# A change to a kernel

A Trainium2 kernel in raw Bass for eight cores. Each change is traced through the code before it is run; then its result is given, and at the end why.

## The inputs

From the reference program:

~~~python
kernel_name = 'mk_seq_postln_d2_jaxref_r8_812db2'
~~~

The reference program's inputs, by name, type and shape, before any split over the cores:

~~~text
L0_attn_x: float32 [4, 512, 512]
L0_attn_wq: float32 [512, 4096]
L0_attn_wk: float32 [512, 1024]
L0_attn_wv: float32 [512, 1024]
L0_attn_wo: float32 [4096, 512]
L0_ffn_w12: float32 [1024, 512]
L0_ffn_b12: float32 [1024]
L0_ffn_w3: float32 [512, 512]
L0_ffn_b3: float32 [512]
L1_attn_w_attn: float32 [512, 1536]
L1_attn_b_attn: float32 [1536]
L1_attn_w_proj: float32 [512, 512]
L1_attn_b_proj: float32 [512]
L1_ffn_w12: float32 [1024, 512]
L1_ffn_b12: float32 [1024]
L1_ffn_w3: float32 [512, 512]
L1_ffn_b3: float32 [512]
~~~

## The kernel

This version passes the check below. Parts that the changes do not touch are left out, as marked.

~~~python
import numpy as np
import concourse.bass as bass
from concourse import mybir
from contextlib import ExitStack
P = 128
CORES = 8
BATCH, SEQ, HID = 4, 512, 512
SHARE = CORES // BATCH
TT = SEQ // P
HC = HID // P
GROUPS, QH, HD = 8, 4, 128
L0_SCALE = float(HD) ** -0.5
H1, D1 = 32, 16
CH = HID // P
HPC = P // D1
PAIRS = HPC // 2
PR = 2 * D1
PV = 64
GR = 4
# ... lines 20 to 37 left out
def build(nc, x, xT, weights, b12, b12_rows, battn, bias_rows, rope, mask0, rel, ident, headscale, out):
# ... lines 39 to 41 left out
    with ctx:
# ... lines 43 to 49 left out
        xn = sb("xn", [P, TT, HID])
# ... lines 51 to 54 left out
        v_hl = sb("v_hl", [P, 2, 2, TT, P], f32r)
        v1 = sb("v1", [P, TT, HID + PV - D1])
        pT_hl = sb("pT_hl", [P, 2, 2, 7 * P], f32r)
        aT_h = sb("aT_h", [P, 4, SEQ], f32r)
        aT_l = sb("aT_l", [P, 4, SEQ], f32r)
# ... lines 60 to 79 left out
        pT_h, pT_l = pT_hl[:, 0], pT_hl[:, 1]
# ... lines 81 to 93 left out
        k1 = ((aT_h[:, 0:2, OWN:SEQ], aT_l[:, 0:2, OWN:SEQ]),
              tuple(pT_all[:, a:a + SEQ].rearrange("p (a k) -> p a k", a=2) for a in (2048, 2048 + SEQ)))
        q1_h, q1_l = aT_h[:, 2:4, OWN:SEQ], aT_l[:, 2:4, OWN:SEQ]
        k_stack = tuple(b[:, :, :, :].rearrange("p l b k -> p (l b) k") for b in (k_hl, q_hl))
        q_stack = (v_hl[:, :, :, :, :].rearrange("p b l (e t) d -> p (b l) e (t d)", e=2),
                   pT_all[:, 0:2048].rearrange("p (r e q) -> p r e q", r=PAIRS, e=2))
        bank = [ctx.enter_context(nc.psum_tensor(f"bank{i}", [P, 512], f32)) for i in range(8)]
        A, S, T, O = bank[0:2], bank[2:4], bank[4:6], bank[6:8]
# ... lines 102 to 124 left out
        s_a_free = [sem(f"proj_bank_free{i}") for i in range(2)]
# ... lines 126 to 129 left out
        s_o = [sem(f"out_bank_full{i}") for i in range(2)]
        s_o_free = [sem(f"out_bank_free{i}") for i in range(2)]
# ... lines 132 to 144 left out
        s_pT = sem("pT_ready")
        s_aT_h = sem("aT_high_done")
        s_aT = sem("aT_ready")
# ... lines 148 to 194 left out
        HALF_TILES = ((0, 1), (2, 3))
        OWN_TILES = (0, 2)
        LN_TILES = (*HALF_TILES, *HALF_TILES, (0,), (2,), OWN_TILES)
        LN_DONE = (0, 2, 4, 6, 8, 9, 10)
        TRANSPOSES = ((0, (0, 1), 0), (1, (2, 3), 256), (2, (0, 1), 0), (3, (2, 3), 256))
        FFNS = ((1, 0, (0, 1)), (2, 256, (2, 3)))
# ... lines 201 to 203 left out
        XT_BANK, UP_BANK, GT_BANK, DOWN_BANK = ((PJ, O[0]), T), bank[1:3], ((PJ, bank[0]), T), O
        def after(eng, s, count):
            if count > 0:
                eng.wait_ge(s, count)
# ... lines 208 to 212 left out
        def split_parts(name, i):
            key, off = slot_of(name)
            half = LOADS[LOAD_NO[name]][2] // 2
            return key, slice(off + i * half, off + (i + 1) * half), stage[:, i, 0:half]
# ... lines 217 to 224 left out
        LAST_UNIT = UNITS - CU
# ... lines 226 to 228 left out
        def heads_of(u):
            if u >= LAST_UNIT + PAIRS:
                return [(LAST_HEAD + u - LAST_UNIT - PAIRS, 1, slice(0, YK))]
            if u >= LAST_UNIT:
                return [(LAST_HEAD + 2 * (u - LAST_UNIT) + e, 0, slice(e * XK, (e + 1) * XK)) for e in range(2)]
            H, j = 2 * (u // 3), u % 3
            if j == 1:
                return [(H + e, 0, slice(e * XK, (e + 1) * XK)) for e in range(2)]
            return [(H + j // 2, 1, slice(0, YK))]
        block = ctx.enter_context(nc.Block())
        @block.sync
        def _(sp):
            def load_half(name, i):
                m = LOAD_NO[name]
                cols = LOADS[m][2] // 2
                after(sp, s_split[i], m)
# ... lines 245 to 248 left out
            def load_bias(k, used):
                after(sp, s_biased, used)
                sp.dma_start(bias_t[:, :], bias_rows[k]).then_inc(s_bias, 16)
            def stack(c):
                def move(dst, src, r):
                    for i, part in enumerate(src):
                        to, rows = slice(PR * i, PR * (i + 1)), slice(PR * r, PR * (r + 1))
                        sp.dma_start(word(dst[to, r]), word(part[rows, :, :])).then_inc(s1_stack[c % 2][r], 16)
                k_h1, k_l1 = k1[c % 2]
                sp.wait_ge(s1_k, c + 1)
                after(sp, s1_s, CU * (c - 1))
                keys = k_stack[c % 2].rearrange("p r (a k) -> p r a k", a=2)
                ahead = 1 if c < 2 else PAIRS
                for r in range(ahead):
                    move(keys, (k_h1, k_l1, k_h1), r)
                sp.wait_ge(s1_q, 2 * c + 2)
                for r in range(PAIRS):
                    move(q_stack[c % 2], (q1_h, q1_h, q1_l), r)
                    if r + ahead < PAIRS:
                        move(keys, (k_h1, k_l1, k_h1), r + ahead)
# ... lines 269 to 277 left out
            for dst, src in ((cos_t, rope[0]), (sin_t, rope[1]), (mask_t, mask0)):
                sp.dma_start(dst, src).then_inc(s_rope, 16)
# ... lines 280 to 283 left out
            for dst, src in ((headscale_t[:, :, :], headscale), (battn_t[:, :], battn), (b12_t[:, :], b12)):
                sp.dma_start(dst, src).then_inc(s_const, 16)
# ... lines 286 to 309 left out
        def _(pool):
            highs = [0]
            def split(name):
                m = LOAD_NO[name]
                for i in range(2):
                    key, part, src = split_parts(name, i)
                    pool.wait_ge(s_stage[i], 16 * m + 16)
                    pool.sem_inc(s_seen["pool"], 1)
                    for a in range(part.start, part.stop, 256):
                        piece, raw = slice(a, a + 256), src[:, a - part.start:a - part.start + 256]
# ... lines 320 to 322 left out
                        last = nc.gpsimd.tensor_tensor(w_l[key][:, piece], raw, word(w_h[key][:, piece]), ALU.subtract)
# ... lines 324 to 334 left out
            for name, _, _ in LOADS[EARLY:LOAD_NO["query1"]]:
                if name[0] in "kqo" and name[-1] in "234567" and len(name) <= 3:
# ... lines 337 to 341 left out
                    else:
                        pool.wait_ge(s_o[1], 4 * g + 4)
                elif name in ("up0a", "up0b"):
                    pool.wait_ge(s_a[1], 3 * (LAST - (name == "up0a")) + 3)
                elif name == "down0":
                    pool.wait_ge(s_o[1], 4 * (LAST - 1) + 4)
                elif name == "key1":
                    pool.wait_ge(s_a[0], 3 * LAST + 2)
                elif name == "value1":
                    add_bias(0, 2, (0, 1))
                    pool.wait_ge(s_wo_last, TT)
# ... lines 353 to 362 left out
            pool.wait_ge(s1_vproj, TT)
# ... lines 364 to 370 left out
        def three(out_ap, ah, al, bh, bl, first=True, last=True, skip=False):
            nc.tensor.matmul(out_ap, ah, bh, start=first, stop=False, skip_group_check=skip)
            nc.tensor.matmul(out_ap, ah, bl, start=False, stop=False, skip_group_check=skip)
            return nc.tensor.matmul(out_ap, al, bh, start=False, stop=last, skip_group_check=skip)
        def project(out_ap, name, width, col, moving, each=None, chunks=range(HC)):
            key, off = slot_of(name)
            for c in chunks:
# ... lines 378 to 380 left out
                last = three(out_ap, w_h[key][:, a:a + P], w_l[key][:, a:a + P],
# ... lines 382 to 387 left out
        def down(out_ap, name, lo, chunks=range(4)):
            key, _ = slot_of(name)
            for c in chunks:
                last = three(out_ap, aT_h[:, c, lo:lo + P], aT_l[:, c, lo:lo + P],
                             w_h[key][:, c * 512:(c + 1) * 512], w_l[key][:, c * 512:(c + 1) * 512],
                             c == 0, c == 3)
            return last
        Q_BANK = ((1, 0), (1, 1), (0, 2), (1, 2))
        def k_bank(n):
            return O[1] if n == 1 else A[0]
        T_BLOCKS = [[(0, 0), (1, 0), (1, 1), (2, 1)], [(2, 2), (3, 2), (3, 3)]]
        @block.tensor
        def _(pe):
# ... lines 401 to 403 left out
            def transpose_x(ev):
                ln, tiles, _ = TRANSPOSES[ev]
                after(pe, s_xT, 2 * ev)
                for i, t in enumerate(tiles):
                    pe.wait_ge(s_ln, LN_DONE[ln] + i + 1)
                    for c in range(HC):
                        at = (c % 2) * 256 + i * P
                        last = nc.tensor.transpose(T[c // 2][:, at:at + P], xn[:, t, c * P:(c + 1) * P], ident_t[:, :])
# ... lines 412 to 417 left out
                return each
            def project_early(out_ap, name, width, moving, ev):
                w, _ = slot_of(name)
                for c in range(HC):
                    if c % 2 == 0:
                        pe.wait_ge(s_tr_h, 2 * ev + c // 2 + 1)
                    a = slice(c * width, c * width + P)
                    nc.tensor.matmul(out_ap, w_h[w][:, a], moving(xT_h, c), start=c == 0, stop=False)
                    nc.tensor.matmul(out_ap, w_l[w][:, a], moving(xT_h, c), start=False, stop=False)
                for c in range(HC):
                    xT_chunk(ev)(c)
                    nc.tensor.matmul(out_ap, w_h[w][:, c * width:c * width + P], moving(xT_l, c), start=False,
                                     stop=c == HC - 1)
            def l0_step(n):
                front, back = n < GROUPS, n > 0
                n1, p, pb = n - 1, n % 2, (n - 1) % 2
                def x_chunk(c):
                    pe.wait_ge(s_x0, c + 1)
                    pe.wait_ge(s_split[c // 2], 1)
                def q_chunk(c):
                    pe.wait_ge(s_split[c // 2], 2)
                def k(n):
                    if n > 0:
                        weights_ready(f"kv{n}")
                    if n != 1:
                        after(pe, s_a_free[0], 3 * n)
                    project(k_bank(n)[:, :], f"kv{n}", 256, 0, all_tokens, x_chunk if n == 0 else None).then_inc(s_a[0], 1)
                def v(n):
                    after(pe, s_a_free[0], 3 * n + (n != 1))
                    project(A[0][:, :], f"kv{n}", 256, P, all_tokens).then_inc(s_a[0], 1)
                def q(n, h):
                    if h == 0 and n > 0:
                        weights_ready(f"q{n}")
                    b, use = Q_BANK[h]
                    after(pe, s_a_free[b], 3 * n + use)
                    project(A[b][:, :], f"q{n}", 512, h * P, all_tokens, q_chunk if n == h == 0 else None) \
                        .then_inc(s_a[b], 1)
                def scores(h):
                    pe.wait_ge(s_q, 4 * n + h + 1)
                    if h == 0:
                        pe.wait_ge(s_k, n + 1)
                    for i in range(TT):
                        if i % 2 == 0:
                            after(pe, s_s_free[i // 2], 4 * n + h)
                        lo = P if i == 0 else 0
                        k0 = (i - 1) * P + lo
                        last = three(S[i // 2][:, (i % 2) * 256 + lo:(i % 2) * 256 + 256],
                                     q_h[:, h % 2, i * P:(i + 1) * P], q_l[:, h % 2, i * P:(i + 1) * P],
                                     k_h[:, p, k0:(i + 1) * P], k_l[:, p, k0:(i + 1) * P])
                        if i % 2 == 1:
                            last.then_inc(s_s[i // 2], 1)
                def transposes(n, h):
                    if n == 0 and h == 0:
                        pe.wait_ge(s_ident, 16)
                    pe.wait_ge(s_p, 4 * n + h + 1)
                    for b in range(2):
                        after(pe, s_t_free[b], (5 * n + h + (h > 0)) if b == 0 else (4 * n + h))
                        for k, (i, j) in enumerate(T_BLOCKS[b]):
                            c0 = (j - i + 1) * P
                            last = nc.tensor.transpose(T[b][:, k * P:(k + 1) * P],
                                                       probs[:, h % 2, i, c0:c0 + P], ident_t[:, :])
                        last.then_inc(s_t[b], 1)
                def v_transposes():
                    pe.wait_ge(s_vT, n + 1)
                    after(pe, s_t_free[0], 5 * n + 1)
                    for t in range(TT):
# ... lines 484 to 517 stand in the diff
                def wo_chunk(c):
                    if c == 0:
                        weights_ready(f"o{n1}")
                        for b in range(2):
                            pe.wait_ge(s_a_free[b], 3 * GROUPS)
                            pe.wait_ge(s_s_free[b], 4 * GROUPS)
                    for t in HALF_TILES[0]:
                        wo_last(t, (c,))
                if front and n != 1:
# ... lines 527 to 557 stand in the diff
                    scores(1)
                    if not back:
                        q(n, 3)
                    transposes(n, 0)
                    if not back:
                        k(1)
                if back and front:
                    wo_tile(1)
                if front:
                    if back:
                        q(n, 3)
                    v_transposes()
                    scores(2)
                    if not back:
                        q(1, 0)
                if back and front:
                    wo_tile(2)
                if front:
                    transposes(n, 1)
                if back and n < LAST:
                    wo_tile(3)
                if front:
                    scores(3)
# ... lines 581 to 587 stand in the diff
            def ffn_up(f, ms):
                needed, lo, _ = FFNS[f]
                def tokens(part, c):
                    return part[:, c, lo:lo + 256]
                for m in ms:
                    name = f"up0{'ab'[m // 2]}"
                    if f == 0 and m % 2 == 0:
                        weights_ready(name)
                    after(pe, s_g, 4 * (f - 1) + m + 1)
                    if m == 0:
                        project_early(bank[m][:, 0:256], name, 512, tokens, needed - 1)
                    else:
                        project(bank[m][:, 0:256], name, 512, (m % 2) * P, tokens)
                    project(bank[m][:, 256:512], name, 512, 256 + (m % 2) * P, tokens).then_inc(s_up, 1)
            def ffn_down(f, chunks):
                _, lo, _ = FFNS[f]
                if f == chunks[0] == 0:
                    weights_ready("down0")
                after(pe, s_added, f)
                for c in chunks:
                    pe.wait_ge(s_gT, 4 * f + c + 1)
                    for i in range(2):
                        last = down(O[i][:, :], "down0", lo + i * P, (c,))
                        if c == 3:
                            last.then_inc(s_down, 1)
            def l1_values(t):
                if t == 0:
                    weights_ready("value1")
                for c in range(HC):
                    if t == 0:
                        xT_chunk(2)(c)
                    last = three(bank[V_BANK[t]][:, :], xT_h[:, c, t * P:(t + 1) * P], xT_l[:, c, t * P:(t + 1) * P],
                                 w_h["o1"][:, c * 512:(c + 1) * 512], w_l["o1"][:, c * 512:(c + 1) * 512],
                                 c == 0, c == HC - 1)
                last.then_inc(s1_vproj, 1)
            def l1_first_keys(c, half):
                if c == 0 and half == 0:
                    weights_ready("key1")
                tokens = slice(half * 256, half * 256 + 256)
                last = project(K_BANK[c][:, tokens], "key1", 512, c * P, lambda part, k: part[:, k, tokens],
                               xT_chunk(3) if half else None)
                if half:
                    last.then_inc(s1_kproj, 1)
            def l1_keys(c, chunks):
                if chunks[0] == 0:
                    pe.wait_ge(s1_qraw, c)
                    after(pe, s1_aT, c - 2)
                last = project(K_BANK[c][:, :], "key1", 512, c * P, all_tokens, chunks=chunks)
                if chunks[-1] == HC - 1:
                    last.then_inc(s1_kproj, 1)
            def l1_queries(c, chunks):
                if chunks[0] == 0:
                    if c == 0:
                        weights_ready("query1")
                        pe.wait_ge(s1_v, 2)
                    elif c > 1:
                        pe.wait_ge(s1_k, c + 1)
                last = project(Q_BANK1[c][:, 0:OWN].rearrange("p (y a s) -> p y a s", y=2, a=2), "query1", 512, c * P,
                               own_tokens, chunks=chunks)
                if chunks[-1] == HC - 1:
                    last.then_inc(s1_qproj, 1)
            def l1_scores(u):
                c = u // CU
                r = heads_of(u)[0][0] % HPC // 2
                if u % 3 == 0 or LAST_UNIT <= u < LAST_UNIT + PAIRS:
                    pe.wait_ge(s1_stack[c % 2][r], 96 * (c // 2 + 1))
                if u == 0:
                    pe.wait_ge(s1_v, 1)
                after(pe, s1_masked, u - 2)
# ... lines 657 to 661 left out
            def l1_transposes(u):
                pe.wait_ge(s1_exp, u + 1)
                after(pe, s1_pT[u % 2], u // 2)
# ... lines 665 to 670 left out
            def l1_pv(u):
                pe.wait_ge(s1_pT[u % 2], u // 2 + 1)
                if u == 0:
                    pe.wait_ge(s1_v, TT)
                g = u // GU if u < LAST_UNIT else GROUPS1 - 2 + (u >= LAST_UNIT + PAIRS)
                if g == 0 or u == group_end(g - 1):
                    after(pe, s1_nat, g - 1)
                for H, which, cols in heads_of(u):
                    to = (which * GR + H % GR if u < LAST_UNIT else H % HPC) * PV
                    keys = 4 if which else 2
                    for j in range(keys):
                        at = cols.start + j * P
                        last = nc.tensor.matmul(O[g % 2][:, to:to + PV], pT1[:, u % 3, at:at + P],
                                                v1[:, j, H * D1:H * D1 + PV], start=j == 0, stop=j == keys - 1)
# ... lines 685 to 700 left out
            def l1_proj(i, chunks):
                for c in chunks:
# ... lines 703 to 710 left out
                    last = down(PROJ_BANK[i][:, :], "proj1", i * P, (c,))
# ... lines 712 to 725 left out
            def own_up(i, half, parts=(0, 1)):
# ... lines 727 to 731 left out
                after(pe, s2_add, (half + 1) * i)
                out_ap, tokens = UP_BANK[half][:, :], slice(i * P, (i + 1) * P)
                for c, part in [(c, part) for part in parts for c in range(HC)]:
                    weights = slice(c * 512, (c + 1) * 512)
# ... lines 736 to 752 left out
            def own_down(i, chunks):
# ... lines 754 to 756 left out
                for c in chunks:
                    if c % 2 == 0:
                        pe.wait_ge(s2_gT, 2 * i + c // 2 + 1)
                    last = down(DOWN_BANK[i][:, :], "down1", i * P, (c,))
# ... lines 761 to 805 left out
                        l1_proj(0, range(CH))
                if k >= 8 and c + 2 < CH:
                    l1_keys(c + 2, range(k - 8, k - 7))
            l1_pv(UNITS - 2)
            l1_pv(UNITS - 1)
            l1_proj(1, (0,))
            l1_last_out_transposes(1)
            own_transposes(0)
            l1_proj(1, range(1, CH))
            own_up(0, 0)
            own_up(0, 1, (0,))
            own_transposes(1)
            own_up(0, 1, (1,))
            own_up(1, 0)
            own_gated_transposes(0, 0)
            own_gated_transposes(0, 1)
            own_up(1, 1)
            own_down(0, range(2))
            own_gated_transposes(1, 0)
            own_down(0, range(2, HC))
            own_gated_transposes(1, 1)
            own_down(1, range(HC))
        @block.scalar
        def _(act):
            def copy(dst, src):
                return nc.scalar.activation(dst, src, ACT.Copy)
            def transpose_x(ev):
                lo = TRANSPOSES[ev][2]
                for b in range(2):
                    act.wait_ge(s_tr, 2 * ev + b + 1)
                    copy(xT_h[:, 2 * b:2 * b + 2, lo:lo + 256], T[b][:, :].rearrange("p (c s) -> p c s", c=2)) \
                        .then_inc(s_tr_h, 1)
            def l0_step(n):
                front, back = n < GROUPS, n > 0
                n1, p = n - 1, n % 2
                def swap(n, item):
                    b, use = (0, 0) if item == 0 else Q_BANK[item - 1]
                    sbuf = item % 2
                    sidx = (3 * n + item // 2) if sbuf == 0 else (2 * n + item // 2)
                    src = k_bank(n) if item == 0 else A[b]
                    act.wait_ge(s_a[b], 3 * n + use + 1)
                    after(act, s_swap_free[sbuf], sidx)
                    copy(work[0:64, sbuf, :], src[64:128, :])
                    copy(work[64:128, sbuf, :], src[0:64, :]).then_inc(s_swap[sbuf], 1)
                def high(n, item):
                    dst = k_h[:, n % 2, :] if item == 0 else q_h[:, (item - 1) % 2, :]
                    act.wait_ge(s_rot, 5 * n + item + 1)
                    copy(dst, work[:, 2 + item % 2, :]).then_inc(s_rot_h, 1)
                def v_copy():
                    act.wait_ge(s_a[0], 3 * n + 2)
                    copy(work[:, 4, :], A[0][:, :]).then_inc(s_vT, 1)
                    act.wait_ge(s_vT, n + 1)
                    act.sem_inc(s_a_free[0], 1)
                def exps(h):
                    for i in range(TT):
                        lo = P if i == 0 else 0
                        act.wait_ge(s_masked, 16 * n + 4 * h + i + 1)
                        col = (h % 2) * 4 + i
                        nc.scalar.activation(probs[:, h % 2, i, lo:256], probs[:, h % 2, i, lo:256], ACT.Exp,
                                             bias=negmax[:, col:col + 1], scale=-1.0,
                                             accum_out=sums[:, col:col + 1]).then_inc(s_exp, 1)
                def pT_high(n, h):
                    for b in range(2):
                        act.wait_ge(s_t[b], (5 * n + 1 + h + (h > 0)) if b == 0 else (4 * n + h + 1))
                        w = len(T_BLOCKS[b]) * P
                        copy(pT_h[:, h % 2, b * 512:b * 512 + w], T[b][:, 0:w]).then_inc(s_pT_h, 1)
# ... lines 872 to 898 stand in the diff
                    swap(n, 3)
                    high(n, 3)
                    pT_high(n, 0)
                    exps(1)
                    swap(n, 4)
                    v_high()
                    high(n, 4)
                    exps(2)
                    if n == 0:
                        swap(1, 0)
                    pT_high(n, 1)
                    exps(3)
                    if n == 0:
                        high(1, 0)
                    aT_high(n, 0)
                    pT_high(n, 2)
            def ffn_tanh(f, m):
                act.wait_ge(s_up, 4 * f + m + 1)
                after(act, s_g, 4 * f + m - 1)
                nc.scalar.activation(work[:, m % 2, 0:256], bank[m][:, 0:256], ACT.Tanh, scale=0.5,
                                     bias=hb12_t[:, m:m + 1]).then_inc(s_tanh, 1)
            def gated_high(f, m):
                lo = FFNS[f][1]
                act.wait_ge(s_g, 4 * f + m + 1)
                copy(aT_h[:, m, lo:lo + 256], work[:, 2 + m % 2, 0:256]).then_inc(s_g_h, 1)
            def gather_own(i):
                act.wait_ge(s_tr, 2 * (2 + i) + 2)
                t = OWN_TILES[i]
                copy(xn[64:P, t, :], xn[64:P, t + 1, :]).then_inc(s1_own, 1)
            def l1_k_high(c):
                for r in range(PAIRS):
                    after(act, s1_stack[c % 2][r], 96 * (c // 2))
                act.wait_ge(s1_kproj, c + 1)
                nc.scalar.activation(k1[c % 2][0], K_BANK[c][:, :].rearrange("p (a k) -> p a k", a=2), ACT.Identity,
                                     bias=battn_t[:, CH + c:CH + c + 1]).then_inc(s1_kh, 1)
            def l1_q_raw(c):
                act.wait_ge(s1_qproj, c + 1)
                after(act, s1_q, 2 * c)
                nc.scalar.activation(q_raw, Q_BANK1[c][:, 0:OWN], ACT.Identity,
                                     bias=battn_t[:, c:c + 1]).then_inc(s1_qraw, 1)
            def l1_q_high(c):
                for r in range(PAIRS):
                    after(act, s1_stack[(c - 1) % 2][r], 96 * ((c + 1) // 2))
                act.wait_ge(s1_qraw, c + 1)
                for e in range(2):
                    nc.scalar.activation(q1_h[:, e, :], q_raw, ACT.Copy, scale=headscale_t[:, c, e:e + 1]) \
                        .then_inc(s1_qh, 1)
            def l1_exp(u):
                act.wait_ge(s1_masked, u + 1)
                for H, which, cols in heads_of(u):
                    nm = (u % RING) * 2 + H % 2
                    pr = probs1[:, u % RING, cols]
                    last = nc.scalar.activation(pr, pr, ACT.Exp, bias=negmax[:, nm:nm + 1], scale=-1.0,
                                                accum_out=sums1[:, which, H:H + 1])
                last.then_inc(s1_exp, 1)
            def l1_pT(u):
                act.wait_ge(s1_t, u + 1)
                after(act, s1_pv, u - 2)
                copy(pT1[:, u % 3, :], T[0][:, :]).then_inc(s1_pT[0], 1)
            def l1_aT_high(c):
                act.wait_ge(s1_natT, c + 1)
                copy(aT_h[:, c, 0:OWN], PJ[:, OWN:2 * OWN]).then_inc(s1_aT_h, 1)
            def l1_last_aT_high(i):
                act.wait_ge(s1_natT, CH + i)
                copy(aT_h[:, CH - 1, i * P:(i + 1) * P], LAST_OUT_BANK[i][:, 0:P]).then_inc(s1_aT_h, 1)
            def own_xT_high(i):
                for b in range(2):
                    act.wait_ge(s2_tr, 2 * i + b + 1)
                    copy(xT_h[:, 2 * b:2 * b + 2, i * P:(i + 1) * P],
# ... lines 968 to 972 left out
            def own_gated_high(i, half):
                act.wait_ge(s2_gtr, 2 * i + half + 1)
                copy(aT_h[:, 2 * half:2 * half + 2, i * P:(i + 1) * P],
                     GT_BANK[i][half][:, 0:256].rearrange("p (c s) -> p c s", c=2)).then_inc(s2_g_h, 1)
            def first_weights_high(name, i):
                key, part, src = split_parts(name, i)
                act.wait_ge(s_stage[i], 16 * LOAD_NO[name] + 16)
                copy(w_h[key][:, part], src).then_inc(s_high0, 1)
            def x_high(c):
                act.wait_ge(s_xraw[c], 16)
                copy(xT_h[:, c, :], x_raw[:, c, :]).then_inc(s_x0_h, 1)
# ... lines 984 to 1045 left out
        def _(dve):
# ... lines 1047 to 1049 left out
                ins.then_inc(c_dve, 1)
                dve.wait_ge(c_dve, count[0])
            def low(dst, src, high):
                return nc.vector.tensor_tensor(dst, src, word(high), ALU.subtract)
            def transpose_x(ev):
                lo = TRANSPOSES[ev][2]
                for b in range(2):
                    dve.wait_ge(s_tr_h, 2 * ev + b + 1)
                    low(xT_l[:, 2 * b:2 * b + 2, lo:lo + 256], T[b][:, :].rearrange("p (c s) -> p c s", c=2),
                        xT_h[:, 2 * b:2 * b + 2, lo:lo + 256]).then_inc(s_xT, 1)
            def l0_step(n):
                front, back = n < GROUPS, n > 0
                n1, p = n - 1, n % 2
                def rotate(n, item):
                    b = 0 if item == 0 else Q_BANK[item - 1][0]
                    sbuf = item % 2
                    sidx = (3 * n + item // 2) if sbuf == 0 else (2 * n + item // 2)
                    rot = work[:, 2 + item % 2, :]
                    dve.wait_ge(s_swap[sbuf], sidx + 1)
                    src = k_bank(n) if item == 0 else A[b]
                    nc.vector.tensor_tensor(rot, src[:, :], cos_t, ALU.mult).then_inc(s_a_free[b], 1)
                    link(nc.vector.tensor_tensor(work[:, sbuf, :], work[:, sbuf, :], sin_t, ALU.mult))
                    nc.vector.tensor_tensor(rot, rot, work[:, sbuf, :], ALU.add).then_inc(s_rot, 1)
                    dve.wait_ge(s_rot, 5 * n + item + 1)
                    dve.sem_inc(s_swap_free[sbuf], 1)
                def rot_low(n, item):
                    dve.wait_ge(s_rot_h, 5 * n + item + 1)
                    rot = work[:, 2 + item % 2, :]
                    if item == 0:
                        low(k_l[:, n % 2, :], rot, k_h[:, n % 2, :]).then_inc(s_k, 1)
                    else:
                        q = (item - 1) % 2
                        low(q_l[:, q, :], rot, q_h[:, q, :]).then_inc(s_q, 1)
                def mask(h):
                    for i in range(TT):
                        lo = P if i == 0 else 0
                        col = (h % 2) * 4 + i
                        if i % 2 == 0:
                            dve.wait_ge(s_s[i // 2], 4 * n + h + 1)
                            dve.sem_inc(s_seen["dve"], 1)
                        nc.vector.tensor_tensor_reduce(
                            out=probs[:, h % 2, i, lo:256], in0=S[i // 2][:, (i % 2) * 256 + lo:(i % 2) * 256 + 256],
                            in1=mask_t[:, i % 2, lo:256], scale=-L0_SCALE, scalar=BIG, op0=ALU.add, op1=ALU.min,
                            accum_out=negmax[:, col:col + 1]).then_inc(s_masked, 1)
                        if i % 2 == 1:
                            dve.wait_ge(s_masked, 16 * n + 4 * h + i + 1)
                            dve.sem_inc(s_s_free[i // 2], 1)
                def normalise(h):
                    c0 = (h % 2) * 4
                    dve.wait_ge(s_exp, 16 * n + 4 * h + 4)
                    link(nc.vector.reciprocal(recips[:, c0:c0 + 4], sums[:, c0:c0 + 4]))
                    for i in range(TT):
                        lo = P if i == 0 else 0
                        pr = probs[:, h % 2, i, lo:256]
                        last = nc.vector.tensor_scalar(pr, pr, recips[:, c0 + i:c0 + i + 1], None, ALU.mult)
                    last.then_inc(s_p, 1)
                def pT_low(n, h):
                    for b in range(2):
                        w = len(T_BLOCKS[b]) * P
                        seg = slice(b * 512, b * 512 + w)
                        dve.wait_ge(s_pT_h, 8 * n + 2 * h + b + 1)
                        low(pT_l[:, h % 2, seg], T[b][:, 0:w], pT_h[:, h % 2, seg]).then_inc(s_t_free[b], 1)
                    dve.wait_ge(s_t_free[1], 4 * n + h + 1)
                    dve.sem_inc(s_pT, 1)
                def v_low():
                    dve.wait_ge(s_v_h, n + 1)
                    low(v_hl[:, p, 1, :, :], T[0][:, :].rearrange("p (t d) -> p t d", d=P),
# ... lines 1117 to 1127 stand in the diff
                    if n1 == LAST:
                        dve.wait_ge(s_wo_last, t + 1)
                        nc.vector.tensor_tensor(xn[:, t, :], bank[t][:, :], xn[:, t, :], ALU.add).then_inc(s_whole, 1)
                        return
                    dve.wait_ge(s_o[t % 2], 4 * n1 + 3 + t // 2)
                    nc.vector.tensor_tensor(xn[:, t, :], O[t % 2][:, :], xn[:, t, :], ALU.add) \
                        .then_inc(s_o_free[t % 2], 1)
# ... lines 1135 to 1154 stand in the diff
                    normalise(0)
                    rotate(n, 3)
                    mask(1)
                    rot_low(n, 3)
                    pT_low(n, 0)
                if back:
                    accumulate(0)
                if front:
                    normalise(1)
                if back:
                    accumulate(1)
                if front:
                    rotate(n, 4)
                    v_low()
                    rot_low(n, 4)
                    mask(2)
                    normalise(2)
                else:
                    dve.wait_ge(s_whole, 2)
                    layernorm(0)
                if back:
                    accumulate(2)
                if front:
                    pT_low(n, 1)
                if back and n != LAST:
                    accumulate(3)
                if front:
                    mask(3)
                if n == LAST:
                    accumulate(3)
                if n == 0:
                    rotate(1, 0)
                if front:
                    normalise(3)
                    if n == 0:
                        rot_low(1, 0)
                    aT_low(n, 0)
                    pT_low(n, 2)
            def ln_tile_stats(k, t):
                link(nc.vector.bn_stats(stats[:, k, :], xn[:, t, :]))
                link(nc.vector.bn_aggr(meanvar[:, k, :], stats[:, k, :]))
            def ln_stats(ln):
                for i, t in enumerate(LN_TILES[ln]):
                    ln_tile_stats(ln_slot(ln, i), t)
            def ln_slot(ln, i):
                return OWN_TILES.index(LN_TILES[ln][i]) if len(LN_TILES[ln]) == 1 else i
            def ln_rsqrt(ln, steps):
                cols = slice(ln_slot(ln, 0), ln_slot(ln, 0) + len(LN_TILES[ln]))
                var, y, z = (newton[:, k, cols] for k in range(3))
                for step in steps:
                    if step == 0:
                        link(nc.vector.tensor_scalar(var, meanvar[:, cols, 1], EPS, None, ALU.add))
                        link(nc.vector.tensor_scalar(y.bitcast(i32), var.bitcast(i32), 1, None, ALU.logical_shift_right))
                        link(nc.vector.tensor_scalar(y.bitcast(i32), y.bitcast(i32), -1.0, RSQRT_MAGIC, ALU.mult, ALU.add))
                    else:
                        link(nc.vector.tensor_tensor(z, y, y, ALU.mult))
                        link(nc.vector.scalar_tensor_tensor(z, z, -0.5, var, ALU.mult, ALU.mult))
                        link(nc.vector.scalar_tensor_tensor(y, z, 1.5, y, ALU.add, ALU.mult))
            def ln_apply(ln):
                for i, t in enumerate(LN_TILES[ln]):
                    k = ln_slot(ln, i)
                    nc.vector.tensor_scalar(xn[:, t, :], xn[:, t, :], meanvar[:, k, 0:1], newton[:, 1, k:k + 1],
                                            ALU.subtract, ALU.mult).then_inc(s_ln, 1)
            def layernorm(ln):
                ln_stats(ln)
                ln_rsqrt(ln, range(4))
                ln_apply(ln)
# ... lines 1222 to 1228 left out
            def gated_low(f, m):
                lo = FFNS[f][1]
                dve.wait_ge(s_g_h, 4 * f + m + 1)
                low(aT_l[:, m, lo:lo + 256], work[:, 2 + m % 2, 0:256], aT_h[:, m, lo:lo + 256]).then_inc(s_gT, 1)
            def ffn_residual(f):
                _, _, tiles = FFNS[f]
                dve.wait_ge(s_biased, 2 * f + 2)
                for i, t in enumerate(tiles):
                    dve.wait_ge(s_down, 2 * f + i + 1)
                    last = nc.vector.tensor_tensor(xn[:, t, :], O[i][:, :], xn[:, t, :], ALU.add)
# ... lines 1239 to 1255 left out
            def l1_mask(u):
                after(dve, s1_t, u - RING + 1)
                dve.wait_ge(s1_s, u + 1)
                dve.sem_inc(s_seen["dve"], 1)
# ... lines 1260 to 1266 left out
            def l1_pT(u):
                dve.wait_ge(s1_t, u + 1)
                after(dve, s1_pv, u - 2)
                nc.vector.tensor_copy(pT1[:, u % 3, :], T[1][:, :]).then_inc(s1_pT[1], 1)
            def l1_normalise(g):
                if g < GROUPS1 - 2:
                    which, per, heads = slice(0, 2), GR, slice(g * GR, (g + 1) * GR)
                else:
                    i = g - (GROUPS1 - 2)
                    which, per, heads = slice(i, i + 1), HPC, slice(LAST_HEAD, H1)
# ... lines 1277 to 1280 left out
                nc.vector.tensor_tensor(
                    nat[:, which, heads.start * D1:heads.stop * D1].rearrange("p w (h d) -> p w h d", d=D1),
                    O[g % 2][:, :].rearrange("p (w h d) -> p w h d", w=w, h=per)[:, :, :, 0:D1],
                    recips1[:, which, heads].unsqueeze(3).to_broadcast([P, w, per, D1]), ALU.mult).then_inc(s1_nat, 1)
            def l1_last_aT_low(i):
                dve.wait_ge(s1_aT_h, CH + i)
                low(aT_l[:, CH - 1, i * P:(i + 1) * P], LAST_OUT_BANK[i][:, 0:P],
                    aT_h[:, CH - 1, i * P:(i + 1) * P]).then_inc(s1_aT, 1)
            def l1_aT_low(c):
                dve.wait_ge(s1_aT_h, c + 1)
                low(aT_l[:, c, 0:OWN], PJ[:, OWN:2 * OWN], aT_h[:, c, 0:OWN]).then_inc(s1_aT, 1)
# ... lines 1292 to 1296 left out
            def own_xT_low(i):
                for b in range(2):
                    dve.wait_ge(s2_tr_h, 2 * i + b + 1)
                    cols = slice(i * P, (i + 1) * P)
                    low(xT_l[:, 2 * b:2 * b + 2, cols],
# ... lines 1302 to 1314 left out
            def own_gated_low(i, half):
                dve.wait_ge(s2_g_h, 2 * i + half + 1)
                dst = (slice(None), slice(2 * half, 2 * half + 2), slice(i * P, (i + 1) * P))
                low(aT_l[dst], GT_BANK[i][half][:, 0:256].rearrange("p (c s) -> p c s", c=2), aT_h[dst]).then_inc(s2_gT, 1)
# ... lines 1319 to 1324 left out
            def first_weights_low(name, i):
                key, part, src = split_parts(name, i)
                dve.wait_ge(s_high0, 2 * LOAD_NO[name] + i + 1)
                low(w_l[key][:, part], src, w_h[key][:, part]).then_inc(s_split[i], 1)
            def x_low(c):
                dve.wait_ge(s_x0_h, c + 1)
                low(xT_l[:, c, :], x_raw[:, c, :], xT_h[:, c, :]).then_inc(s_x0, 1)
# ... lines 1332 to 1345 left out
            dve.wait_ge(s_whole, TT)
# ... lines 1347 to 1426 left out
def token_order(share):
    own, other = np.arange(64) + 64 * share, np.arange(64) + 64 * (1 - share)
    local = [np.concatenate([own, other]), np.concatenate([other, own])]
    return local, np.concatenate([t * P + local[t % 2] for t in range(TT)])
def own_positions(order):
    return [np.concatenate([order[t * P:t * P + 64], order[(t + 1) * P + 64:(t + 2) * P]]) for t in (0, 2)]
def position_tables(share):
# ... lines 1434 to 1441 left out
        before = np.where(local[1 - parity][None, :] > q, 0.0, -BIG)
# ... lines 1443 to 1445 left out
    for q, keys in zip(own_positions(order), (XK, YK)):
        r = order[None, :keys] - q[:, None]
# ... lines 1448 to 1450 left out
def kernel(**inputs):
# ... lines 1452 to 1459 left out
    gq = QH * HD
# ... lines 1461 to 1464 left out
    for n in range(LAYERS):
# ... lines 1466 to 1469 left out
        weights[f"down{n}"] = slab(g[f"L{n}_ffn_w3"].T)
# ... lines 1471 to 1486 left out
    for core in range(CORES):
# ... lines 1488 to 1490 left out
        maps.append({**shared, **position_tables(share),
                     "x": np.ascontiguousarray(xb.reshape(TT, P, HID).transpose(1, 0, 2)),
# ... lines 1493 to 1500 left out
    for core in range(CORES):
# ... lines 1502 to 1505 left out
~~~

## The check

Each version is built for the chip and then run in the instruction-level simulator with its race detector on. The run must end, and the outputs must be finite and agree with the reference within bounds. A version can fail by a data race, a semaphore race, a deadlock, NaN or inf, wrong values, a read of memory that it has not written, or a refusal by the build. The simulator fills memory that was never written with NaN and refuses most reads of bytes that still belong to an earlier tile.

## Change 1, to the kernel above

~~~diff
--- before.py
+++ after.py
@@ -484,34 +484,36 @@
                         last = nc.tensor.transpose(T[0][:, t * P:(t + 1) * P], work[:, 4, t * P:(t + 1) * P],
                                                    ident_t[:, :])
                     last.then_inc(s_t[0], 1)
-                def pv(n, h):
-                    b, p = h % 2, n % 2
-                    pe.wait_ge(s_pT, 4 * n + h + 1)
-                    if h == 0:
+                def pv_pair(n, a):
+                    p = n % 2
+                    pe.wait_ge(s_pT, 4 * n + 2 * a + 2)
+                    if a == 0:
                         pe.wait_ge(s_v, n + 1)
-                    after(pe, s_o_free[b], 4 * n + h // 2)
-                    for j in range(TT):
-                        w = 2 * P if j < 3 else P
-                        seg = slice(j * 2 * P, j * 2 * P + w)
-                        last = three(O[b][:, j * P:j * P + w], v_hl[:, p, 0, j, :], v_hl[:, p, 1, j, :],
-                                     pT_h[:, h % 2, seg], pT_l[:, h % 2, seg], j == 0, j == 3, skip=True)
-                    last.then_inc(s_o[b], 1)
+                    def keys(b, j, lo, w, first, last):
+                        to = O[b][:, :].rearrange("p (e q) -> p e q", e=2)[:, :, lo:lo + w]
+                        seg = slice(j * 2 * P + (P if j == 1 and b == 1 else 0), None)
+                        seg = slice(seg.start, seg.start + w)
+                        return three(to, v_hl[:, p, 0, j, :], v_hl[:, p, 1, j, :],
+                                     pT_h[:, 0:2, seg], pT_l[:, 0:2, seg], first, last)
+                    after(pe, s_o_free[0], 4 * n + a)
+                    keys(0, 0, 0, 2 * P, True, False)
+                    keys(0, 1, P, P, False, True).then_inc(s_o[0], 1)
+                    after(pe, s_o_free[1], 4 * n + a)
+                    keys(1, 2, 0, 2 * P, True, False)
+                    keys(1, 1, 0, P, False, False)
+                    keys(1, 3, P, P, False, True).then_inc(s_o[1], 1)
                 def wo_tile(t):
                     b = t % 2
                     if t == 0:
                         weights_ready(f"o{n1}")
-                        pe.wait_ge(s_aT, 4 * n1 + 3)
+                    if t % 2 == 0:
+                        pe.wait_ge(s_aT, 4 * n1 + 3 + t // 2)
                     after(pe, s_o_free[b], 4 * n1 + 2 + t // 2)
-                    if t == 0:
-                        down(O[b][:, :], f"o{n1}", 0, range(3))
-                        pe.wait_ge(s_aT, 4 * n1 + 4)
-                        down(O[b][:, :], f"o{n1}", 0, (3,)).then_inc(s_o[b], 1)
-                    else:
-                        down(O[b][:, :], f"o{n1}", t * P).then_inc(s_o[b], 1)
+                    down(O[b][:, :], f"o{n1}", t * P).then_inc(s_o[b], 1)
                 def wo_last(t, chunks):
                     for c in chunks:
-                        if t == 0:
-                            pe.wait_ge(s_aT, 4 * n1 + c + 1)
+                        if c % 2 == 0 and t % 2 == 0:
+                            pe.wait_ge(s_aT, 4 * n1 + c + t // 2 + 1)
                         last = down(bank[t][:, :], f"o{n1}", t * P, (c,))
                     if chunks[-1] == HC - 1:
                         last.then_inc(s_wo_last, 1)
@@ -527,31 +529,29 @@
                     k(n)
                 if n == 1:
                     pe.wait_ge(s_a_free[0], 3 + 1)
-                if back:
-                    pv(n1, 1)
                 if front and n != 1:
                     q(n, 0)
                 if back:
                     transposes(n1, 3)
-                    if not front:
-                        wo_chunk(0)
-                    pv(n1, 2)
                 if front and n != 1:
                     v(n)
                 if front:
                     q(n, 1)
                 if back:
                     if not front:
+                        wo_chunk(0)
                         wo_chunk(1)
-                    pv(n1, 3)
+                    pv_pair(n1, 1)
                 if front:
                     scores(0)
                     q(n, 2)
                 if back and not front:
+                    for t in HALF_TILES[1]:
+                        wo_last(t, (0, 1))
                     wo_chunk(2)
                     wo_chunk(3)
                     for t in HALF_TILES[1]:
-                        wo_last(t, range(QH))
+                        wo_last(t, (2, 3))
                 elif back:
                     wo_tile(0)
                 if front:
@@ -581,7 +581,7 @@
                 if n == LAST:
                     wo_tile(3)
                 if front:
-                    pv(n, 0)
+                    pv_pair(n, 0)
                     if not back:
                         v(1)
                     transposes(n, 2)
@@ -872,27 +872,25 @@
                 def v_high():
                     act.wait_ge(s_t[0], 5 * n + 2)
                     copy(v_hl[:, p, 0, :, :], T[0][:, :].rearrange("p (t d) -> p t d", d=P)).then_inc(s_v_h, 1)
-                def aT_high(n, h):
-                    act.wait_ge(s_o[h % 2], 4 * n + h // 2 + 1)
-                    copy(aT_h[:, h, :], O[h % 2][:, :]).then_inc(s_aT_h, 1)
+                def aT_high(n, a):
+                    for b in range(2):
+                        act.wait_ge(s_o[b], 4 * n + a + 1)
+                        copy(aT_h[:, 2 * a:2 * a + 2, 256 * b:256 * b + 256],
+                             O[b][:, :].rearrange("p (e q) -> p e q", e=2)).then_inc(s_aT_h, 1)
                 if front and n != 1:
                     swap(n, 0)
                     high(n, 0)
-                if back:
-                    aT_high(n1, 1)
                 if front:
                     swap(n, 1)
                 if back:
                     pT_high(n1, 3)
                 if front:
                     high(n, 1)
-                if back:
-                    aT_high(n1, 2)
                 if front:
                     v_copy()
                     swap(n, 2)
                 if back:
-                    aT_high(n1, 3)
+                    aT_high(n1, 1)
                 if front:
                     high(n, 2)
                     exps(0)
@@ -1117,11 +1115,14 @@
                         v_hl[:, p, 0, :, :]).then_inc(s_v, 1)
                     dve.wait_ge(s_v, n + 1)
                     dve.sem_inc(s_t_free[0], 1)
-                def aT_low(n, h):
-                    dve.wait_ge(s_aT_h, 4 * n + h + 1)
-                    low(aT_l[:, h, :], O[h % 2][:, :], aT_h[:, h, :]).then_inc(s_aT, 1)
-                    dve.wait_ge(s_aT, 4 * n + h + 1)
-                    dve.sem_inc(s_o_free[h % 2], 1)
+                def aT_low(n, a):
+                    for b in range(2):
+                        done = 4 * n + 2 * a + b + 1
+                        dst = (slice(None), slice(2 * a, 2 * a + 2), slice(256 * b, 256 * b + 256))
+                        dve.wait_ge(s_aT_h, done)
+                        low(aT_l[dst], O[b][:, :].rearrange("p (e q) -> p e q", e=2), aT_h[dst]).then_inc(s_aT, 1)
+                        dve.wait_ge(s_aT, done)
+                        dve.sem_inc(s_o_free[b], 1)
                 def accumulate(t):
                     if n1 == 0 and t == 0:
                         dve.wait_ge(s_x, 16)
@@ -1135,20 +1136,15 @@
                 if front and n != 1:
                     rotate(n, 0)
                     rot_low(n, 0)
-                if back:
-                    aT_low(n1, 1)
                 if front:
                     rotate(n, 1)
                 if back:
                     pT_low(n1, 3)
                 if front:
                     rot_low(n, 1)
-                if back:
-                    aT_low(n1, 2)
-                if front:
                     rotate(n, 2)
                 if back:
-                    aT_low(n1, 3)
+                    aT_low(n1, 1)
                 if front:
                     rot_low(n, 2)
                     mask(0)
~~~

### Trace

1. The diff, hunk by hunk.
   - PE: `pv` becomes `pv_pair(n, a)`, writing O[0] (query tiles 0,1) and O[1] (tiles 2,3) for two heads. It touches pT_h/pT_l, v_hl, s_pT, s_v, s_o, s_o_free. `skip=True` is gone.
   - PE: `wo_tile` and `wo_last` wait on s_aT at new counts.
   - PE step: `pv(n1,1)`, `pv(n1,2)` and `pv(n1,3)` are removed, `pv_pair(n1,1)` is added, `wo_chunk(0)` moves, and the second-half `wo_last` is split (0,1)/(2,3).
   - PE step end: `pv(n, 0)` becomes `pv_pair(n, 0)`.
   - ACT: `aT_high(n, a)` copies two half-token blocks, and its calls drop to (n,0) and (n1,1).
   - DVE: `aT_low` does the same, with s_o_free[b] incremented once per bank. Calls are regrouped and `rotate(n, 2)` joins the earlier `if front`.

2. Are the probability segments right? `T_BLOCKS` puts (query, key) blocks in order (0,0),(1,0),(1,1),(2,1),(2,2),(3,2),(3,3) at offsets 0,128,…,768. `keys(0,0,0,2P)` reads 0:256, which is queries 0,1 for key 0. `keys(0,1,P,P)` reads 256:384 = (1,1) into columns 128:256 of each head. `keys(1,2,0,2P)` reads 512:768 = (2,2),(3,2). `keys(1,1,0,P)` reads 384:512 = (2,1). `keys(1,3,P,P)` reads 768:896 = (3,3). All seven blocks are used once, each in its place.

3. Is the accumulation sound? In each bank the first matmul has start=True and spans all 512 columns. By the Trainium skill's PSUM page, that clears the bank's bits and sets those of the written columns, so the narrower later matmuls add. The output is 2×256 = 512 fp32, one bank. What the group check does with a stop on a sub-range is not shown. Every later range lies inside the started one, so nothing printed makes it a fault.

4. Counts on s_o and s_o_free. Per group before the last each bank gets two pair completions and two wo tiles, 4 as before. `aT_high` waits s_o[b] ≥ 4n+a+1: 1, 2 for n=0. `wo_tile` waits s_o_free[b] ≥ 4n1+2+t//2: 2, 3. `accumulate` waits s_o at 4n1+3+t//2. For n=7, `pv_pair(7,0)` waits s_o_free ≥ 28, which seven full groups give. The counts agree.

5. s_aT. Increments run 4n+2a+b+1. `wo_tile(0)` waits 4n1+3 (both pairs, tokens 0:256; the earlier pair is implied) and `wo_tile(2)` waits 4n1+4. `wo_last`: c=0,t=0 → +1; c=0,t=2 → +2; c=2,t=0 → +3; c=2,t=2 → +4. Tiles 1 and 3 follow 0 and 2 on the same queue. These match the halves read.

6. Can pT slot 0 be overwritten early by head 2? ACT runs `aT_high(n, 0)` before `pT_high(n, 2)`, and it waits s_o[0] and s_o[1], so both banks of pair 0 are done. DVE's `aT_low(n, 0)` waits s_aT_h, which follows. `pT_high(n1,3)` comes later still, and `pT_high(n, 0)` follows `aT_high(n1, 1)`. Closed by the two-bank wait.

7. O[1] has another user: `return O[1] if n == 1 else A[0]`, so the key projection of group 1 lives in O[1]. In step 0, PE runs `k(1)` after `transposes(n, 0)`. Who reads it, and when? ACT's `swap(1, 0)` copies from `k_bank(1)`, and DVE's `rotate(1, 0)` reads `src[:, :]` from it and increments s_a_free[0]. Group 0 gives s_a_free[0] three increments (K, V, query head 2), so this one is the fourth. The old `pv(0,1)`, first writer of O[1] after k(1), stood in step 1 behind `pe.wait_ge(s_a_free[0], 3 + 1)`. That wait still stands in step 1.

8. `pv_pair(0, 0)` now stands at the end of step 0, ahead of that wait, and writes O[1]. What does it wait for?
   - `pe.wait_ge(s_pT, 4 * n + 2 * a + 2)` is s_pT ≥ 2, given by DVE's `pT_low(0, 1)`.
   - s_v ≥ 1, given by `v_low` in step 0.
   - `after(pe, s_o_free[0], 0)` and `after(pe, s_o_free[1], 0)` emit nothing, since `after` needs count > 0.

9. Does any of these imply `rotate(1, 0)`? DVE's step 0 order from there is `pT_low(n, 1)`, `mask(3)`, then `if n == 0: rotate(1, 0)`. s_pT reaches 2 before `mask(3)`, so it says nothing about the rotate.

10. Do earlier PE waits imply it? `scores(3)` waits s_q ≥ 4 and s_s_free ≥ 3, the latter from `mask(2)`. `q(1, 0)` waits s_a_free[1] ≥ 3, group 0 only. `transposes(0,1)` waits s_p ≥ 2 and s_t_free of earlier items. `wo_tile` is absent at n=0. `v(1)` waits only s_a_free[0] ≥ 3 and stands after the pair. None reaches the fourth increment.

11. ACT's side: `swap(1, 0)` precedes `pT_high(0, 1)`, whose s_pT_h is needed for s_pT = 2. ACT's read is therefore ordered, though only if copies complete in order, as its FIFO and the later chain suggest. DVE's read stays unordered.

12. Timing: `mask(3)` needs the S banks from `scores(3)`. PE issues the pair right after `scores(3)`: six matmuls into O[0], then nine into O[1]. DVE must do four mask reductions with two waits, and then reads O[1] in `rotate(1, 0)`. The write probably comes first or overlaps, so group 1's key would also be damaged.

13. Remaining places. Is there a deadlock? PE's pair 0 needs DVE's `pT_low(0,1)`, which needs ACT's `pT_high(0,1)` after `swap(1,0)`. That needs k(1), already issued. `aT_low` follows normally, and there is no cycle. In the last step `wo_chunk(0)` waits on frees of front steps, already past. The DVE merge under `if front` keeps its guard.

14. Weighing: the accumulation, counts and pT reuse hold. The fault is PE's write of O[1] in `pv_pair(0, 0)` against DVE's read of group 1's key in `rotate(1, 0)`, with no semaphore between them. The race detector should report it in step 0, before any wrong output is compared. The forecast is a data race on bank O[1].

Verdict before the run: it fails with a data race (chance of passing: 4 in 100).

### Result

The version failed with a data race.

~~~text
PsumBankConflict: PSUM bank conflict (core 0): DVE READ(bank7) and the earlier PE WRITE(bank7) both use PSUM bank 7, partitions 0-31, and nothing orders them: the earlier instruction is PE instruction #170 and engine DVE is only synchronized with PE instructions through #162.
Prior Instruction I-1392 :  PE Matmult out=[dt.float32@bank7_set:[[512, 128], [1, 512]]] in=[dt.float32r@pT_hl_set+2304:[[3584, 128], [896, 2], [1, 256]], dt.float32r@v_hl_set+256:[[2048, 128], [1, 128]]] start_tensor_calc=False stop_tensor_calc=False tile_size=(128, 128) tile_position=(0, 0) 
Current Instruction I-6016 : DVE TensorTensor wait:S[swapped0]>=4 out=[dt.float32@work_set+1024:[[2560, 128], [1, 512]]] in=[dt.float32@bank7_set:[[512, 128], [1, 512]], dt.float32@tables_set:[[1536, 128], [1, 512]]] op=AluOpType.mult  update:S[proj_bank_free0]++1
~~~

## Trying a fix

Steps 7 to 11 found this: bank7 is O[1]; I-1392 is the second matmul of `keys(1, 2, ...)` in `pv_pair(0, 0)`, and I-6016 is the cosine multiply of `rotate(1, 0)`. The O[1] write must wait for that multiply's increment, s_a_free[0] ≥ 4; O[0] needs no such wait.

~~~diff
--- before.py
+++ after.py
@@ -500,4 +500,6 @@
                     keys(0, 1, P, P, False, True).then_inc(s_o[0], 1)
                     after(pe, s_o_free[1], 4 * n + a)
+                    if n == a == 0:
+                        pe.wait_ge(s_a_free[0], 3 + 1)
                     keys(1, 2, 0, 2 * P, True, False)
                     keys(1, 1, 0, P, False, False)
~~~

The fourth increment is that of `rotate(1, 0)`, which itself waits for both swap copies, so both readers precede the write. A deadlock is the new risk: the rotate needs `mask(3)`, `scores(3)` and `swap(1, 0)`, all independent of the pair. `v(1)` stands after the wait, so ACT cannot supply the count early. What remains is a fault hidden later, such as the group check on a sub-range stop or a count in a left-out line. Chance of passing: 88 in 100.

The patched version passed the check.

The run confirms that this race is gone and that the build, the checks and the values hold; the patched version was not run on a chip. The patch cures the fault. It gives up the overlap, in step 0 alone, of the `O[1]` half of `pv_pair(0, 0)` and the PE work queued behind it with DVE's work up to that multiply. The old wait under `if n == 1` is now redundant and could go.

## Why change 1 failed

The deciding rule stands in the message and in the Trainium skill's PSUM page: two engines may not use one bank and quadrant unordered. Before the change, `pe.wait_ge(s_a_free[0], 3 + 1)` in step 1 stood between the key's last reader and the next write of its bank. By that page a chip could be harmed too, with `PSUM_COLLISION` and bad reads, if the two accesses overlap in time. The key may also be overwritten before it is read (not run).

The trace in hindsight. The forecast was right. Steps 7 to 9 decided it: the key in `O[1]`, the old wait left in step 1, and `s_pT` ≥ 2 met before the rotate. Step 12 miscounts in "four mask reductions with two waits": `mask(3)` makes four waits, two on `s_s` and two on `s_masked`. The same step's "would also be damaged" is an estimate; the message shows only that the write came earlier and was unordered. Step 10's "None reaches the fourth increment" passed over `weights_ready("q1")`, whose body is left out; the message settles that doubt, since it says that nothing orders the two. The group-check doubt in step 3 is settled for the simulator by the patched version, which passed and keeps those matmul calls without `skip`.

To carry over. When a change moves a PSUM write earlier in an engine's queue, list every other tenant of that bank, including special cases such as `return O[1] if n == 1 else A[0]`, and check that, before the moved write, the queue still waits for every earlier access that another engine makes to the bank, here the last read of the key.
